# A change to a kernel

A Trainium2 kernel in Tile for eight cores. Each change is traced through the code before it is run; then its result is given, and at the end why.

## The inputs

From the reference program:

~~~python
kernel_name = 'mk_prb_d1_jaxref_r4_11a978'
~~~

The reference program's inputs, by name, type and shape, before any split over the cores:

~~~text
L0_attn_x: bfloat16 [1, 4096, 256]
L0_attn_wq: bfloat16 [256, 256]
L0_attn_wk: bfloat16 [256, 256]
L0_attn_wv: bfloat16 [256, 256]
L0_attn_wgq: bfloat16 [256, 128]
L0_attn_wgk: bfloat16 [256, 128]
L0_attn_wgv: bfloat16 [256, 128]
L0_attn_r_out_w: bfloat16 [128, 256]
L0_attn_gate_local_w: bfloat16 [16, 16]
L0_attn_gate_remote_w: bfloat16 [16, 16]
L0_attn_w_out: bfloat16 [256, 256]
L0_ffn_Wr: bfloat16 [8, 256]
L0_ffn_W1: bfloat16 [8, 1024, 256]
L0_ffn_W2: bfloat16 [8, 256, 1024]
L0_ffn_W3: bfloat16 [8, 1024, 256]
~~~

## The kernel

This version passes the check below. Lines that stand in the diff are not repeated here, as marked.

~~~python
# ... lines 1 to 3 stand in the diff
from concourse import mybir
G = [list(range(8))]
BF = mybir.dt.bfloat16
F32 = mybir.dt.float32
F16 = mybir.dt.float16
AF = mybir.ActivationFunctionType
OP = mybir.AluOpType
AX = mybir.AxisListType
C = 112
NE = 7
def input_shard_spec():
    s = ("core_a", "core_b", "hbm")
# ... lines 16 to 22 stand in the diff
    p = np.arange(128)[:, None]
    f = np.arange(128)[None, :]
    ident = (p == f).astype(np.float32)
    tri = (p <= f).astype(np.float32)
    ones = np.ones((128, 128), np.float32)
    poolm = np.zeros((128, 2), np.float32)
    poolm[:64, 0] = 1 / 64
    poolm[64:, 1] = 1 / 64
    i = np.arange(64)[None, :]
    band = ((p > i) & (p <= i + 64)).astype(np.float32)
    band2 = np.concatenate([band, band], 1)
    cb = np.concatenate([ident, tri, ones, band2, poolm], 1).astype(bf)
    tab = np.zeros((8, 128, 128 + 512), np.float32)
    t = np.arange(512)[None, :]
    for r in range(8):
        b0 = band2.copy()
        if r == 0:
# ... lines 40 to 121 stand in the diff
            for j in range(4):
                T.transpose(t[:, j * 128:(j + 1) * 128], xb[:, j, k * 128:(k + 1) * 128], ident)
            A.copy(xT[:, k, :], t[:])
        wrT = sb.tile([128, 2, 8], BF, name="wrT")
# ... lines 126 to 132 stand in the diff
        for j in range(4):
            for k in range(2):
                T.matmul(lg[:, j * 8:(j + 1) * 8], xT[:, k, j * 128:(j + 1) * 128], wrT[:, k, :], start=(k == 0), stop=(k == 1))
        swr = sb.tile([128, 8], F32, name="swr")
        V.tensor_copy(swr[:], lg[:, 32:40])
        l = sb.tile([128, 4, 8], F32, name="l")
# ... lines 139 to 145 stand in the diff
        oh = sb.tile([128, 4, 7], BF, name="oh")
        rev = cft[:, 9:37].rearrange("p (j e) -> p j e", j=4)
        V.tensor_reduce(mx[:], l[:, :, 1:8], AX.X, OP.max)
        V.tensor_tensor(w_[:], l[:, :, 1:8], mx[:].unsqueeze(2).to_broadcast([128, 4, 7]), OP.is_equal)
# ... lines 150 to 170 stand in the diff
        g0 = sb.tile([128, 4], F32, name="g0")
        ge = sb.tile([128, 4], F32, name="ge")
        ma = sb.tile([128, 4], F32, name="ma")
# ... lines 174 to 324 stand in the diff
                T.matmul(sc[r][64 * eo:64 * eo + 64, :], GKT[32 * r:32 * r + 32, :], GQ[32 * r:32 * r + 32, eo, :], start=True, stop=True)
        pls = []
        for r in range(4):
            pe = sb.tile([128, 512], BF, name=f"pel{r}")
# ... lines 329 to 334 stand in the diff
            t = ps((128, 272))
            for jj in range(2):
                j = jp * 2 + jj
                for r in range(4):
                    T.matmul(t[:, jj * 136 + r * 34:jj * 136 + (r + 1) * 34], pls[r][:, j * 128:(j + 1) * 128],
                             GVx[:, r, :, :].rearrange("p e d -> p (e d)"), start=True, stop=True)
            tv = t[:].rearrange("p (j h d) -> p j h d", j=2, d=17)
            ls = rlsum[:, 2 * jp:2 * jp + 2, :]
            V.tensor_copy(ls, tv[:, :, :, 16])
            rl = wk.tile([128, 2, 8], F32, name="rl2")
            V.reciprocal(rl[:], ls)
# ... lines 346 to 402 stand in the diff
                T.matmul(a[:], wall[0][:, f, k * 128:(k + 1) * 128], own[:, k, :], start=(k == 0), stop=(k == 1))
            for k in range(2):
                T.matmul(b[:], wall[0][:, f, 256 + k * 128:384 + k * 128], own[:, k, :], start=(k == 0), stop=(k == 1))
# ... lines 406 to 422 stand in the diff
                a, b = ps((128, 4 * C)), ps((128, 4 * C))
                for i in range(4):
                    f = q * 4 + i
# ... lines 426 to 445 stand in the diff
            for i in range(2):
                cc.wait_inc(cc.sems[i], 16, acquire=[fin[i]])
        ov = out[0].rearrange("(r j p) d -> p r j d", r=8, p=128)
        for i in range(2):
            for jj in range(2):
                eng = nc.sync if jj == 0 else nc.scalar
                eng.dma_start(out=ov[:, :, 2 * i + jj, :], in_=fin[i][:, :, jj * 256:(jj + 1) * 256])
~~~

## The check

Each version is built for the chip and then run in the instruction-level simulator with its race detector on. The run must end, and the outputs must be finite and agree with the reference within bounds. A version can fail by a data race, a semaphore race, a deadlock, NaN or inf, wrong values, a read of memory that it has not written, or a refusal by the build. The simulator fills memory that was never written with NaN and refuses most reads of bytes that still belong to an earlier tile. Tile gives a tile its slot at its first write; tiles of one tag take their slots in the order in which the code first writes them, while other ready work may be reordered; a deadlock over slots is found when the kernel is built. The race detector takes semaphore waits and drains, with what follows from them, as order. Queue order serves between TensorE's matmuls and transposes, except in the row-tile case below; on another engine it does not order a compute instruction's write after an earlier compute instruction's read, whatever the distance. It also counts as data races, when nothing orders them, two engines on one PSUM bank and 32-partition quadrant, reads included; two matmuls from different row tiles of one tiling mode into one bank and quadrant; and two Pool instructions in which different Q7 cores both read or both write the same 16 partitions, the cores being counted from each operand's start partition. A wait on an engine's compute instruction covers its earlier compute instructions. Most reads of SBUF or PSUM bytes last written under another tensor's name are refused, padding included.

## Change 1, to the kernel above

~~~diff
--- before.py
+++ after.py
@@ -1,3 +1,4 @@
+from contextlib import ExitStack
 import numpy as np
 import ml_dtypes
 import concourse.bass as bass
@@ -16,7 +17,7 @@
     return {
         "L0_ffn_W1": (None, s, None),
         "L0_ffn_W3": (None, s, None),
-        "L0_ffn_W2": (None, None, s),
+        "L0_ffn_W2": (None, s, None),
     }
 def _consts():
     bf = ml_dtypes.bfloat16
@@ -40,82 +41,132 @@
             b0[:64] = 0
         tab[r, :, :128] = b0
         tab[r, :, 128:] = (p % 64) <= (r * 8 + t // 64)
-    ch = np.concatenate([np.broadcast_to(np.arange(C * NE)[None, :], (128, C * NE)), ident, ones], 1).astype(np.float16)
-    cf = np.zeros((128, 2 + NE + 28 + 1), np.float32)
+    cf = np.zeros((128, 46), np.float32)
     cf[:, 0] = 0.25 * ((np.arange(128) % 32) < 16)
     cf[:, 1] = 0.25 * ((np.arange(128) % 32) >= 16)
     cf[:, 2:2 + NE] = np.arange(128)[:, None] + C * np.arange(NE)[None, :]
     cf[:, 9:37] = np.tile(7 - np.arange(7), 4)[None, :]
     cf[:, 37] = -0.5
-    return cb, tab.astype(bf), ch, cf
+    cf[:, 38:46] = (np.arange(128)[:, None] // 16) == np.arange(8)[None, :]
+    return cb, tab.astype(bf), cf
 def kernel(tc, ins, outs):
     nc = tc.nc
     out = outs[0]
     V, A, P_, T = nc.vector, nc.scalar, nc.gpsimd, nc.tensor
     x = ins["L0_attn_x"][0]
-    cb, tab, ch, cf = _consts()
+    cb, tab, cf = _consts()
     cb_d = nc.inline_tensor(cb, name="cb_d")
     tab_d = nc.inline_tensor(tab, name="tab_d")
-    ch_d = nc.inline_tensor(ch, name="ch_d")
     cf_d = nc.inline_tensor(cf, name="cf_d")
     pid = nc.sync.partition_id()
     with tc.sbuf_pool(name="sb", bufs=1) as sb, tc.sbuf_pool(name="wk", bufs=2) as wk, \
             tc.psum_pool(name="ps", bufs=6) as pp, tc.psum_pool(name="pa", bufs=1) as pa:
         def ps(shape=(128, 512), dt=F32):
             return pp.tile(list(shape), dt, name="psb", tag="ps")
-        xb = sb.tile([128, 4, 256], BF, name="xb")
-        xh = sb.tile([64, 256], BF, name="xh")
-        nc.sync.dma_start(out=xb[:], in_=x[bass.ds(pid * 512, 512), :].rearrange("(j p) d -> p j d", p=128))
-        nc.sync.dma_start(out=xh[:], in_=x[bass.ds((pid * 512 + 4032) % 4096, 64), :])
         cbt = sb.tile([128, cb.shape[1]], BF, name="cbt")
         nc.scalar.dma_start(out=cbt[:], in_=cb_d[:, :])
         ident, tri, ones, band, poolm = cbt[:, 0:128], cbt[:, 128:256], cbt[:, 256:384], cbt[:, 384:512], cbt[:, 512:514]
         w13 = sb.tile([128, 2, 8, 256], BF, name="w13", tag="sA")
-        w1, w3 = w13[:, 0], w13[:, 1]
-        w2 = sb.tile([128, 8, 2, 128], BF, name="w2", tag="sB")
-        for s in (slice(0, 1), slice(1, 8)):
-            nc.sync.dma_start(out=w1[:, s], in_=ins["L0_ffn_W1"][s].rearrange("e f d -> f e d"))
-            nc.sync.dma_start(out=w3[:, s], in_=ins["L0_ffn_W3"][s].rearrange("e f d -> f e d"))
-            nc.sync.dma_start(out=w2[:, s], in_=ins["L0_ffn_W2"][s].rearrange("e (b p) f -> p e b f", p=128))
-        cft = sb.tile([128, cf.shape[1]], F32, name="cft")
-        nc.scalar.dma_start(out=cft[:], in_=cf_d[:, :])
-        wr = sb.tile([8, 256], BF, name="wr")
-        nc.scalar.dma_start(out=wr[:], in_=ins["L0_ffn_Wr"][:, :])
+        w2 = sb.tile([128, 2, 1024], BF, name="w2", tag="sB")
+        W1d, W3d = ins["L0_ffn_W1"], ins["L0_ffn_W3"]
+        W2d = ins["L0_ffn_W2"][:, :, :].rearrange("e d f -> (e d) f").rearrange("(g p) f -> p g f", p=128)
+        xb = sb.tile([128, 4, 256], BF, name="xb")
+        xh = sb.tile([64, 256], BF, name="xh")
         wts = {}
-        for nm in ("wq", "wk", "wv", "wgq", "wgk", "wgv", "w_out"):
+        def wload(eng, nm):
             d = ins["L0_attn_" + nm]
             t = sb.tile([128, 2, d.shape[1]], BF, name="t_" + nm)
-            nc.scalar.dma_start(out=t[:], in_=d[:, :].rearrange("(k p) n -> p k n", p=128))
+            eng.dma_start(out=t[:], in_=d[:, :].rearrange("(k p) n -> p k n", p=128))
             wts[nm] = t
-        rout = sb.tile([128, 256], BF, name="rout")
-        nc.gpsimd.dma_start(out=rout[:], in_=ins["L0_attn_r_out_w"][:, :])
-        gw = sb.tile([128, 2, 256], BF, name="gw")
-        for i, nm in enumerate(("gate_local_w", "gate_remote_w")):
-            nc.gpsimd.dma_start(out=gw[:, i, :], in_=ins["L0_attn_" + nm][:, :].rearrange("h d -> (h d)").unsqueeze(0).to_broadcast([128, 256]))
-        cht = sb.tile([128, ch.shape[1]], F16, name="cht")
-        nc.gpsimd.dma_start(out=cht[:], in_=ch_d[:, :])
-        io16, id16, on16 = cht[:, 0:C * NE], cht[:, C * NE:C * NE + 128], cht[:, C * NE + 128:C * NE + 256]
+        nc.scalar.dma_start(out=w13[:, 0, 0], in_=W1d[0])
+        nc.scalar.dma_start(out=w13[:, 1, 0], in_=W3d[0])
+        nc.sync.dma_start(out=xb[:], in_=x[bass.ds(pid * 512, 512), :].rearrange("(j p) d -> p j d", p=128))
+        nc.sync.dma_start(out=xh[:], in_=x[bass.ds((pid * 512 + 4032) % 4096, 64), :])
+        nc.sync.dma_start(out=w2[:, 0], in_=W2d[:, 0])
+        cft = sb.tile([128, cf.shape[1]], F32, name="cft")
+        nc.gpsimd.dma_start(out=cft[:], in_=cf_d[:, :])
+        wr = sb.tile([8, 256], BF, name="wr")
+        nc.gpsimd.dma_start(out=wr[:], in_=ins["L0_ffn_Wr"][:, :])
+        wload(nc.scalar, "wq")
+        wload(nc.scalar, "wk")
+        for s_ in (slice(1, 4), slice(4, 8)):
+            nc.sync.dma_start(out=w13[:, 0, s_], in_=W1d[s_].rearrange("e f d -> f e d"))
+            nc.sync.dma_start(out=w13[:, 1, s_], in_=W3d[s_].rearrange("e f d -> f e d"))
+            if s_.start == 1:
+                wload(nc.sync, "wv")
+                wload(nc.sync, "wgq")
+        nc.sync.dma_start(out=w2[:, 1], in_=W2d[:, 1])
+        gw = sb.tile([128, 2, 2], BF, name="gw")
+        with nc.allow_non_contiguous_dma(reason="tiny gate columns"):
+            for i, nm in enumerate(("gate_local_w", "gate_remote_w")):
+                nc.gpsimd.dma_start(out=gw[:, i, :], in_=ins["L0_attn_" + nm][:, :].rearrange("(k h) d -> (h d) k", k=2))
         tabt = sb.tile([128, 640], BF, name="tabt")
         nc.sync.dma_start(out=tabt[:], in_=tab_d[bass.ds(pid, 1), :, :].rearrange("o p f -> p (o f)"))
         lmask = tabt[:, 128:640]
+        for nm in ("wgk", "wgv", "w_out"):
+            wload(nc.sync, nm)
+        rout = sb.tile([128, 256], BF, name="rout")
+        nc.sync.dma_start(out=rout[:], in_=ins["L0_attn_r_out_w"][:, :])
         st = sb.tile([128, 5, 6], F32, name="st")
         mv = sb.tile([128, 5, 2], F32, name="mv")
         rs = sb.tile([128, 5], F32, name="rs")
         nh = sb.tile([128, 5], F32, name="nh")
         P_.memset(nh[:], -0.5)
-        P_.memset(mv[:], 0.0)
+        P_.memset(mv[:], 1.0)
+        P_.tensor_tensor(rs[:], mv[:, :, 1], nh[:], OP.pow)
+        mine = [sb.tile([128, 768], BF, name=f"mine{e}") for e in range(8)]
+        wall = [sb.tile([128, 8, 768], BF, name=f"wall{e}") for e in range(8)]
+        pl_mine = sb.tile([128, 2, 8], BF, name="pl_mine")
+        pl_all = sb.tile([128, 8, 16], BF, name="pl_all")
+        es = ExitStack()
+        cc = es.enter_context(tc.collective(replica_groups=G, shared_outs=[pl_all[:]] + [w[:] for w in wall], sems=9))
+        es.enter_context(tc.manual_schedule(engines={mybir.EngineType.PE, mybir.EngineType.Activation, mybir.EngineType.DVE}))
+        def w13T(e, evac):
+            t = ps((128, 512), BF)
+            for b in range(2):
+                T.transpose(t[:, b * 128:(b + 1) * 128], w13[:, 0, e, b * 128:(b + 1) * 128], ident)
+                T.transpose(t[:, 256 + b * 128:384 + b * 128], w13[:, 1, e, b * 128:(b + 1) * 128], ident)
+            evac(mine[e][:, 0:512], t[:])
+        def w2T(g, evac):
+            t = ps((128, 8, 4, 32), BF)
+            for f in range(8):
+                T.transpose(t[:, f].rearrange("p e d -> p (e d)"), w2[:, g, f * 128:(f + 1) * 128], ident)
+            for i in range(4):
+                evac(mine[g * 4 + i][:, 512:768].rearrange("p (f d) -> p f d", d=32), t[:, :, i, :])
+        def send(e):
+            cc.remote_dma_broadcast_einops(wall[e][:], mine[e][:], remote_sem=cc.sems[e], repeat="R p f -> S p R f")
+        def w2v(e, f):
+            return wall[e][:, :, 512 + f * 32:544 + f * 32]
+        w13T(0, A.copy)
+        V.bn_stats(st[:, 0, :], xb[:, 0, :])
+        V.bn_stats(st[:, 1, :], xb[:, 1, :])
+        w2T(0, A.copy)
+        send(0)
         for j in range(4):
-            V.bn_stats(st[:, j, :], xb[:, j, :])
+            if j >= 2:
+                V.bn_stats(st[:, j, :], xb[:, j, :])
             V.bn_aggr(mv[:, j, :], st[:, j, :])
         V.bn_stats(st[0:64, 4, :], xh[:])
         V.bn_aggr(mv[0:64, 4, :], st[0:64, 4, :])
-        P_.tensor_scalar(rs[:], mv[:, :, 1], 1e-5, None, OP.add)
+        V.tensor_scalar(rs[:], mv[:, :, 1], 1e-5, None, OP.add)
         P_.tensor_tensor(rs[:], rs[:], nh[:], OP.pow)
-        xn = sb.tile([128, 4, 256], BF, name="xn")
-        xnh = sb.tile([64, 256], BF, name="xnh")
-        for j in range(4):
-            V.tensor_scalar(xn[:, j, :], xb[:, j, :], mv[:, j, 0:1], rs[:, j:j + 1], OP.subtract, OP.mult)
-        V.tensor_scalar(xnh[:], xh[:], mv[0:64, 4, 0:1], rs[0:64, 4:5], OP.subtract, OP.mult)
+        io16 = sb.tile([128, C * NE], F16, name="io16")
+        P_.iota(io16[:], [[1, C * NE]], base=0, channel_multiplier=0, allow_small_or_imprecise_dtypes=True)
+        io16 = io16[:]
+        idon = sb.tile([128, 256], F16, name="idon")
+        P_.tensor_copy(idon[:, 0:128], ident)
+        P_.memset(idon[:, 128:256], 1.0)
+        id16, on16 = idon[:, 0:128], idon[:, 128:256]
+        Vx = sb.tile([128, 8, 16, 17], BF, name="Vx")
+        P_.memset(Vx[:, :, :, 16:17], 1.0)
+        mfull = sb.tile([128, 2, 4, 128], BF, name="mfull")
+        P_.tensor_copy(mfull[:, 0, 1:4, :], band.unsqueeze(1).to_broadcast([128, 3, 128]))
+        P_.tensor_copy(mfull[:, 1, :, :], band.unsqueeze(1).to_broadcast([128, 4, 128]))
+        P_.tensor_copy(mfull[:, 0, 0, :], tabt[:, 0:128])
+        GVx = sb.tile([128, 4, 2, 17], BF, name="GVx")
+        P_.memset(GVx[:], 0.0)
+        P_.memset(GVx[0:64, :, 0, 16:17], 1.0)
+        P_.memset(GVx[64:128, :, 1, 16:17], 1.0)
         xT = sb.tile([128, 2, 512], BF, name="xT")
         for k in range(2):
             t = ps(dt=BF)
@@ -126,7 +177,9 @@
         t = ps((128, 16), BF)
         for k in range(2):
             T.transpose(t[:, k * 8:(k + 1) * 8], wr[:, k * 128:(k + 1) * 128], ident[0:8, 0:8])
-        V.tensor_copy(wrT[:].rearrange("p k e -> p (k e)"), t[:])
+        A.copy(wrT[:].rearrange("p k e -> p (k e)"), t[:])
+        w13T(1, A.copy)
+        send(1)
         lg = ps((128, 64))
         for k in range(2):
             T.matmul(lg[:, 32:40], ones, wrT[:, k, :], start=(k == 0), stop=(k == 1))
@@ -139,7 +192,29 @@
         mb = mv[:, 0:4, 0:1].to_broadcast([128, 4, 8])
         V.tensor_tensor(l[:], mb, swr[:].unsqueeze(1).to_broadcast([128, 4, 8]), OP.mult)
         V.tensor_tensor(l[:], lg[:, 0:32].rearrange("p (j e) -> p j e", j=4), l[:], OP.subtract)
+        xn = sb.tile([128, 4, 256], BF, name="xn")
+        xnh = sb.tile([64, 256], BF, name="xnh")
+        for j in range(4):
+            V.tensor_scalar(xn[:, j, :], xb[:, j, :], mv[:, j, 0:1], rs[:, j:j + 1], OP.subtract, OP.mult)
+        V.tensor_scalar(xnh[:], xh[:], mv[0:64, 4, 0:1], rs[0:64, 4:5], OP.subtract, OP.mult)
         V.tensor_tensor(l[:], l[:], rs[:, 0:4].unsqueeze(2).to_broadcast([128, 4, 8]), OP.mult)
+        xnT = sb.tile([128, 2, 576], BF, name="xnT")
+        own = xnT[:, :, 64:576]
+        for k in range(2):
+            t = ps(dt=BF)
+            for j in range(4):
+                T.transpose(t[:, j * 128:(j + 1) * 128], xn[:, j, k * 128:(k + 1) * 128], ident)
+            V.tensor_copy(xnT[:, k, 64:576], t[:])
+        t = ps((128, 128), BF)
+        for k in range(2):
+            T.transpose(t[:, k * 64:(k + 1) * 64], xnh[:, k * 128:(k + 1) * 128], ident[0:64, 0:64])
+        A.copy(xnT[:, :, 0:64], t[:].rearrange("p (k t) -> p k t", k=2))
+        t = ps((128, 16))
+        for k in range(2):
+            for j in range(4):
+                T.matmul(t[:, k * 8 + 2 * j:k * 8 + 2 * j + 2], xn[:, j, k * 128:(k + 1) * 128], poolm, start=True, stop=True)
+        A.copy(pl_mine[:].rearrange("p k c -> p (k c)"), t[:])
+        cc.remote_dma_broadcast_einops(pl_all[:], pl_mine[:].rearrange("p k c -> p (k c)"), remote_sem=cc.sems[8], repeat="R p f -> S p R f")
         mx = sb.tile([128, 4], F32, name="mx")
         m2 = sb.tile([128, 4], F32, name="m2")
         w_ = sb.tile([128, 4, 7], F32, name="w_")
@@ -150,21 +225,10 @@
         V.tensor_tensor(w_[:], w_[:], rev, OP.mult)
         V.tensor_reduce(m2[:], w_[:], AX.X, OP.max)
         V.tensor_tensor(oh[:], rev, m2[:].unsqueeze(2).to_broadcast([128, 4, 7]), OP.is_equal)
-        pc = ps((128, 32))
-        T.matmul(pc[:, 0:28], tri, oh[:].rearrange("p j e -> p (j e)"), start=True, stop=False, skip_group_check=True)
-        for i in range(3):
-            n = 3 - i
-            T.matmul(pc[:, 7 * (i + 1):28].rearrange("p (j e) -> p j e", e=7), ones, oh[:, i:i + 1, :].to_broadcast([128, n, 7]),
-                     start=False, stop=(i == 2), skip_group_check=True)
         pos = sb.tile([128, 4], F32, name="pos")
         kb = sb.tile([128, 4], F32, name="kb")
         key = sb.tile([128, 4], F32, name="key")
-        V.tensor_tensor(w_[:], pc[:, 0:28].rearrange("p (j e) -> p j e", j=4), oh[:], OP.mult)
-        V.tensor_reduce(pos[:], w_[:], AX.X, OP.add)
         V.tensor_scalar(kb[:], m2[:], -float(C), float(7 * C - 1), OP.mult, OP.add)
-        V.tensor_scalar(key[:], pos[:], float(C), 1200.0, OP.is_gt, OP.mult)
-        V.tensor_tensor(key[:], key[:], pos[:], OP.add)
-        V.tensor_tensor(key[:], key[:], kb[:], OP.add)
         gx = sb.tile([128, 4, 8], F32, name="gx")
         pz = sb.tile([128, 4], F32, name="pz")
         pt = sb.tile([128, 4], F32, name="pt")
@@ -174,151 +238,141 @@
         V.tensor_tensor(ma[:], mx[:], l[:, :, 0], OP.max)
         P_.tensor_tensor(gx[:], l[:], ma[:].unsqueeze(2).to_broadcast([128, 4, 8]), OP.subtract)
         P_.tensor_tensor(pt[:], mx[:], ma[:], OP.subtract)
+        Qeo = sb.tile([128, 2, 2, 512], BF, name="Qeo")
+        KT = sb.tile([128, 2, 576], BF, name="KT")
+        def qk(hh):
+            t = ps()
+            for k in range(2):
+                T.matmul(t[:], wts["wq"][:, k, hh * 128:(hh + 1) * 128], own[:, k, :], start=(k == 0), stop=(k == 1))
+            for eo in range(2):
+                A.activation(Qeo[:, hh, eo, :], t[:], AF.Identity, scale=cft[:, eo:eo + 1])
+            for lo, hi in ((0, 320), (320, 576)):
+                t = ps((128, hi - lo))
+                for k in range(2):
+                    T.matmul(t[:], wts["wk"][:, k, hh * 128:(hh + 1) * 128], xnT[:, k, lo:hi], start=(k == 0), stop=(k == 1))
+                V.tensor_copy(KT[:, hh, lo:hi], t[:])
+        def vproj(n2):
+            t = ps()
+            for i in range(2):
+                n = n2 * 2 + i
+                for k in range(2):
+                    T.matmul(t[:, i * 256:(i + 1) * 256], xnT[:, k, 64 * n:64 * n + 128], wts["wv"][:, k, :], start=(k == 0), stop=(k == 1))
+            V.tensor_copy(Vx[:, 2 * n2:2 * n2 + 2, :, 0:16], t[:].rearrange("p (n h d) -> p n h d", n=2, h=16))
+        def scores(bh, hh):
+            sc = [ps() for _ in range(4)]
+            for i in range(4):
+                n = bh * 4 + i
+                for r in range(4):
+                    T.matmul(sc[r][:, i * 128:(i + 1) * 128].rearrange("p (e q) -> p e q", e=2), KT[32 * r:32 * r + 32, hh, 64 * n:64 * n + 128],
+                             Qeo[32 * r:32 * r + 32, hh, :, 64 * n:64 * n + 64], start=True, stop=True)
+            pes = []
+            for r in range(4):
+                pe = wk.tile([128, 4, 2, 64], BF, name="pe", tag="pe", bufs=6)
+                A.activation(pe[:].rearrange("p n e q -> p (n e q)"), sc[r][:], AF.Exp)
+                V.tensor_tensor(pe[:].rearrange("p n e q -> p n (e q)"), pe[:].rearrange("p n e q -> p n (e q)"), mfull[:, bh], OP.mult)
+                pes.append(pe)
+            return pes
+        def pvmm(bh, hh, pes, pv):
+            for r in range(4):
+                for i in range(4):
+                    n = bh * 4 + i
+                    for eo in range(2):
+                        h = hh * 8 + r * 2 + eo
+                        T.matmul(pv[64 * (n % 2):64 * (n % 2) + 64, i // 2, h * 17:h * 17 + 17], pes[r][:, i, eo, :], Vx[:, n, h, :],
+                                 start=True, stop=True)
+        att = sb.tile([128, 4, 256], BF, name="att")
+        lsum = sb.tile([128, 4, 16], F32, name="lsum")
+        gts = sb.tile([128, 4, 2, 16], F32, name="gts")
+        def pvfin(bh, pv):
+            pvv = pv[:, :, 0:272].rearrange("p j (h d) -> p j h d", d=17)
+            ls = lsum[:, 2 * bh:2 * bh + 2, :]
+            V.tensor_copy(ls, pvv[:, :, :, 16])
+            rl = wk.tile([128, 2, 16], F32, name="rl")
+            V.reciprocal(rl[:], ls)
+            V.tensor_tensor(rl[:], rl[:], gts[:, 2 * bh:2 * bh + 2, 0, :], OP.mult)
+            for jj in range(2):
+                V.tensor_tensor(att[:, 2 * bh + jj, :].rearrange("p (h d) -> p h d", d=16), pvv[:, jj, :, 0:16],
+                                rl[:, jj, :].unsqueeze(2).to_broadcast([128, 16, 16]), OP.mult)
+        qk(0)
+        w13T(2, A.copy)
+        send(2)
+        p00 = scores(0, 0)
+        pc = ps((128, 32))
+        T.matmul(pc[:, 0:28], tri, oh[:].rearrange("p j e -> p (j e)"), start=True, stop=False, skip_group_check=True)
+        for i in range(3):
+            n = 3 - i
+            T.matmul(pc[:, 7 * (i + 1):28].rearrange("p (j e) -> p j e", e=7), ones, oh[:, i:i + 1, :].to_broadcast([128, n, 7]),
+                     start=False, stop=(i == 2), skip_group_check=True)
         A.activation(gx[:], gx[:], AF.Exp)
         A.activation(pt[:], pt[:], AF.Exp)
+        qk(1)
+        V.tensor_tensor(w_[:], pc[:, 0:28].rearrange("p (j e) -> p j e", j=4), oh[:], OP.mult)
+        V.tensor_reduce(pos[:], w_[:], AX.X, OP.add)
+        V.tensor_scalar(key[:], pos[:], float(C), 1200.0, OP.is_gt, OP.mult)
+        V.tensor_tensor(key[:], key[:], pos[:], OP.add)
+        V.tensor_tensor(key[:], key[:], kb[:], OP.add)
+        p01 = scores(0, 1)
+        for n2 in range(4):
+            vproj(n2)
+        G2 = sb.tile([128, 2, 2, 8], BF, name="G2")
+        for hh in range(2):
+            for i in range(2):
+                P_.tensor_tensor(G2[:, hh, i, :], cft[:, 38:46], gw[:, i, hh:hh + 1].to_broadcast([128, 8]), OP.mult)
+        t = ps((128, 4, 2, 16))
+        for j in range(4):
+            for hh in range(2):
+                for eo in range(2):
+                    T.matmul(t[:, j, :, hh * 8:hh * 8 + 8], Qeo[:, hh, eo, j * 128:(j + 1) * 128], G2[:, hh, :, :],
+                             start=(eo == 0), stop=(eo == 1))
+        A.activation(gts[:], t[:], AF.Tanh, scale=2.0)
+        P_.tensor_scalar(gts[:], gts[:], 0.5, 0.5, OP.mult, OP.add)
         V.tensor_reduce(pz[:], gx[:], AX.X, OP.add)
         V.reciprocal(pz[:], pz[:])
         P_.tensor_tensor(g0[:], gx[:, :, 0], pz[:], OP.mult)
         P_.tensor_tensor(ge[:], pt[:], pz[:], OP.mult)
         P_.tensor_tensor(pz[:], g0[:], ge[:], OP.add)
         P_.tensor_scalar(pz[:], pz[:], 1e-9, None, OP.max)
+        pv = pa.tile([128, 2, 512], F32, name="pv", tag="acc")
+        pvmm(0, 0, p00, pv)
+        w13T(3, A.copy)
+        send(3)
+        p10 = scores(1, 0)
+        pvmm(0, 1, p01, pv)
+        pvfin(0, pv)
+        GQ = sb.tile([128, 2, 512], BF, name="GQ")
+        t = ps()
+        for k in range(2):
+            T.matmul(t[:], wts["wgq"][:, k, :], own[:, k, :], start=(k == 0), stop=(k == 1))
+        for eo in range(2):
+            A.activation(GQ[:, eo, :], t[:], AF.Identity, scale=cft[:, eo:eo + 1])
+        cc.wait_inc(cc.sems[8], 16, acquire=[pl_all[:]])
+        plc = sb.tile([128, 2, 64], BF, name="plc")
+        P_.tensor_copy(plc[:].rearrange("p k (r c) -> p k r c", c=8), pl_all[:].rearrange("p r (k c) -> p k r c", c=8))
+        p11 = scores(1, 1)
         V.reciprocal(pz[:], pz[:])
         P_.tensor_tensor(g0[:], g0[:], pz[:], OP.mult)
         P_.tensor_tensor(ge[:], ge[:], pz[:], OP.mult)
-        mine = [sb.tile([128, 768], BF, name=f"mine{e}") for e in range(8)]
-        wall = [sb.tile([128, 8, 768], BF, name=f"wall{e}") for e in range(8)]
-        pl_mine = sb.tile([128, 2, 8], BF, name="pl_mine")
-        pl_all = sb.tile([128, 8, 16], BF, name="pl_all")
-        for e in range(8):
-            t = ps((128, 768), BF)
-            for b in range(2):
-                T.transpose(t[:, b * 128:(b + 1) * 128], w1[:, e, b * 128:(b + 1) * 128], ident)
-                T.transpose(t[:, 256 + b * 128:384 + b * 128], w3[:, e, b * 128:(b + 1) * 128], ident)
-                T.transpose(t[:, 512 + b * 128:640 + b * 128], w2[:, e, b, :], ident)
-            if e % 2 == 0:
-                V.tensor_copy(mine[e][:], t[:])
-            else:
-                A.copy(mine[e][:], t[:])
-        t = ps((128, 16))
-        for k in range(2):
-            for j in range(4):
-                T.matmul(t[:, k * 8 + 2 * j:k * 8 + 2 * j + 2], xn[:, j, k * 128:(k + 1) * 128], poolm, start=True, stop=True)
-        V.tensor_copy(pl_mine[:].rearrange("p k c -> p (k c)"), t[:])
-        with tc.collective(replica_groups=G, shared_outs=[pl_all[:]] + [w[:] for w in wall], sems=9) as cc:
-            def send(e):
-                cc.remote_dma_broadcast_einops(wall[e][:], mine[e][:], remote_sem=cc.sems[e], repeat="R p f -> S p R f")
-            send(0)
-            cc.remote_dma_broadcast_einops(pl_all[:], pl_mine[:].rearrange("p k c -> p (k c)"), remote_sem=cc.sems[8], repeat="R p f -> S p R f")
-            for e in range(1, 8):
-                send(e)
-            cc.wait_inc(cc.sems[8], 16, acquire=[pl_all[:]])
-            for e in range(8):
-                cc.wait_inc(cc.sems[e], 16, acquire=[wall[e][:]])
-        xnT = sb.tile([128, 2, 576], BF, name="xnT")
-        for k in range(2):
-            t = ps(dt=BF)
-            for j in range(4):
-                T.transpose(t[:, j * 128:(j + 1) * 128], xn[:, j, k * 128:(k + 1) * 128], ident)
-            V.tensor_copy(xnT[:, k, 64:576], t[:])
-        t = ps((128, 128), BF)
-        for k in range(2):
-            T.transpose(t[:, k * 64:(k + 1) * 64], xnh[:, k * 128:(k + 1) * 128], ident[0:64, 0:64])
-        V.tensor_copy(xnT[:, :, 0:64], t[:].rearrange("p (k t) -> p k t", k=2))
-        own = xnT[:, :, 64:576]
-        Qeo = sb.tile([128, 2, 8, 2, 64], BF, name="Qeo")
-        KT = sb.tile([128, 2, 576], BF, name="KT")
-        for hh in range(2):
-            t = ps()
-            for k in range(2):
-                T.matmul(t[:], wts["wq"][:, k, hh * 128:(hh + 1) * 128], own[:, k, :], start=(k == 0), stop=(k == 1))
-            for eo in range(2):
-                A.activation(Qeo[:, hh, :, eo, :], t[:].rearrange("p (n q) -> p n q", n=8), AF.Identity, scale=cft[:, eo:eo + 1])
-            for lo, hi in ((0, 320), (320, 576)):
-                t = ps((128, hi - lo))
-                for k in range(2):
-                    T.matmul(t[:], wts["wk"][:, k, hh * 128:(hh + 1) * 128], xnT[:, k, lo:hi], start=(k == 0), stop=(k == 1))
-                V.tensor_copy(KT[:, hh, lo:hi], t[:])
-        Vx = sb.tile([128, 8, 16, 17], BF, name="Vx")
-        P_.memset(Vx[:, :, :, 16:17], 1.0)
-        for n2 in range(4):
-            t = ps()
-            for i in range(2):
-                n = n2 * 2 + i
-                for k in range(2):
-                    T.matmul(t[:, i * 256:(i + 1) * 256], xnT[:, k, 64 * n:64 * n + 128], wts["wv"][:, k, :], start=(k == 0), stop=(k == 1))
-            V.tensor_copy(Vx[:, 2 * n2:2 * n2 + 2, :, 0:16], t[:].rearrange("p (n h d) -> p n h d", n=2, h=16))
-        GQ = sb.tile([128, 2, 512], BF, name="GQ")
-        t = ps()
-        for k in range(2):
-            T.matmul(t[:], wts["wgq"][:, k, :], own[:, k, :], start=(k == 0), stop=(k == 1))
-        for eo in range(2):
-            A.activation(GQ[:, eo, :], t[:], AF.Identity, scale=cft[:, eo:eo + 1])
-        Wg = sb.tile([128, 2, 32], BF, name="Wg")
-        gtmp = sb.tile([128, 2, 2, 256], F32, name="gtmp", tag="sC")
-        gred = sb.tile([128, 2, 32], F32, name="gred")
-        for i in range(2):
-            P_.tensor_tensor(gtmp[:, :, i, :], wts["wq"][:], gw[:, i, :].unsqueeze(1).to_broadcast([128, 2, 256]), OP.mult)
-        V.tensor_reduce(gred[:].rearrange("p k h -> p (k h)"), gtmp[:].rearrange("p k i (h d) -> p (k i h) d", d=16), AX.X, OP.add)
-        P_.tensor_copy(Wg[:], gred[:])
-        gts = sb.tile([128, 4, 32], F32, name="gts")
-        t = ps((128, 128))
+        S = sb.tile([128, 4, C * NE], BF, name="S")
+        dg = sb.tile([128, 4, 128], F16, name="dg")
         for j in range(4):
-            for k in range(2):
-                T.matmul(t[:, j * 32:(j + 1) * 32], own[:, k, j * 128:(j + 1) * 128], Wg[:, k, :], start=(k == 0), stop=(k == 1))
-        A.activation(gts[:].rearrange("p j h -> p (j h)"), t[:], AF.Tanh, scale=0.5)
-        P_.tensor_scalar(gts[:], gts[:], 0.5, 0.5, OP.mult, OP.add)
-        mfull = sb.tile([128, 2, 4, 128], BF, name="mfull")
-        P_.tensor_copy(mfull[:, 0, 0, :], tabt[:, 0:128])
-        P_.tensor_copy(mfull[:, 0, 1:4, :], band.unsqueeze(1).to_broadcast([128, 3, 128]))
-        P_.tensor_copy(mfull[:, 1, :, :], band.unsqueeze(1).to_broadcast([128, 4, 128]))
-        att = sb.tile([128, 4, 256], BF, name="att")
-        lsum = sb.tile([128, 4, 16], F32, name="lsum")
-        for bh in range(2):
-            pv = pa.tile([128, 2, 512], F32, name="pv", tag="acc")
-            for hh in range(2):
-                sc = [ps() for _ in range(4)]
-                for i in range(4):
-                    n = bh * 4 + i
-                    for r in range(4):
-                        T.matmul(sc[r][:, i * 128:(i + 1) * 128], KT[32 * r:32 * r + 32, hh, 64 * n:64 * n + 128],
-                                 Qeo[32 * r:32 * r + 32, hh, n, :, :].rearrange("p e q -> p (e q)"), start=True, stop=True)
-                for r in range(4):
-                    pe = wk.tile([128, 4, 2, 64], BF, name="pe", tag="pe", bufs=5)
-                    A.activation(pe[:].rearrange("p n e q -> p (n e q)"), sc[r][:], AF.Exp)
-                    V.tensor_tensor(pe[:].rearrange("p n e q -> p n (e q)"), pe[:].rearrange("p n e q -> p n (e q)"), mfull[:, bh], OP.mult)
-                    for i in range(4):
-                        n = bh * 4 + i
-                        for eo in range(2):
-                            h = hh * 8 + r * 2 + eo
-                            T.matmul(pv[64 * (n % 2):64 * (n % 2) + 64, i // 2, h * 17:h * 17 + 17], pe[:, i, eo, :], Vx[:, n, h, :],
-                                     start=True, stop=True)
-            pvv = pv[:, :, 0:272].rearrange("p j (h d) -> p j h d", d=17)
-            ls = lsum[:, 2 * bh:2 * bh + 2, :]
-            V.tensor_copy(ls, pvv[:, :, :, 16])
-            rl = wk.tile([128, 2, 16], F32, name="rl")
-            V.reciprocal(rl[:], ls)
-            V.tensor_tensor(rl[:], rl[:], gts[:, 2 * bh:2 * bh + 2, 0:16], OP.mult)
-            for jj in range(2):
-                V.tensor_tensor(att[:, 2 * bh + jj, :].rearrange("p (h d) -> p h d", d=16), pvv[:, jj, :, 0:16],
-                                rl[:, jj, :].unsqueeze(2).to_broadcast([128, 16, 16]), OP.mult)
-        plc = sb.tile([128, 2, 64], BF, name="plc")
-        V.tensor_copy(plc[:].rearrange("p k (r c) -> p k r c", c=8), pl_all[:].rearrange("p r (k c) -> p k r c", c=8))
+            V.tensor_scalar(S[:, j, :], io16, key[:, j:j + 1], None, OP.is_equal)
+            V.tensor_scalar(dg[:, j, :], id16, key[:, j:j + 1], None, OP.mult)
         GKT = sb.tile([128, 64], BF, name="GKT")
-        t = ps((128, 64))
-        for k in range(2):
-            T.matmul(t[:], wts["wgk"][:, k, :], plc[:, k, :], start=(k == 0), stop=(k == 1))
-        V.tensor_copy(GKT[:], t[:])
-        GVx = sb.tile([128, 4, 2, 17], BF, name="GVx")
-        P_.memset(GVx[:], 0.0)
-        P_.memset(GVx[0:64, :, 0, 16:17], 1.0)
-        P_.memset(GVx[64:128, :, 1, 16:17], 1.0)
-        t = ps((128, 128))
+        t = ps((128, 256))
+        for k in range(2):
+            T.matmul(t[:, 0:64], wts["wgk"][:, k, :], plc[:, k, :], start=(k == 0), stop=(k == 1))
         for eo in range(2):
             for k in range(2):
-                T.matmul(t[64 * eo:64 * eo + 64, :], plc[:, k, :], wts["wgv"][:, k, :], start=(k == 0), stop=(k == 1))
+                T.matmul(t[64 * eo:64 * eo + 64, 128:256], plc[:, k, :], wts["wgv"][:, k, :], start=(k == 0), stop=(k == 1))
+        V.tensor_copy(GKT[:], t[:, 0:64])
         for eo in range(2):
             V.tensor_copy(GVx[64 * eo:64 * eo + 64, :, eo, 0:16],
-                          t[64 * eo:64 * eo + 64, :].rearrange("p (r e d) -> p r e d", e=2, d=16)[:, :, eo, :])
+                          t[64 * eo:64 * eo + 64, 128:256].rearrange("p (r e d) -> p r e d", e=2, d=16)[:, :, eo, :])
+        w2T(1, V.tensor_copy)
+        w13T(4, V.tensor_copy)
+        send(4)
+        pv = pa.tile([128, 2, 512], F32, name="pv", tag="acc")
+        pvmm(1, 0, p10, pv)
         sc = [ps() for _ in range(4)]
         for r in range(4):
             for eo in range(2):
@@ -329,6 +383,17 @@
             A.activation(pe[:], sc[r][:], AF.Exp)
             V.tensor_tensor(pe[:], pe[:], lmask, OP.mult)
             pls.append(pe)
+        pvmm(1, 1, p11, pv)
+        pvfin(1, pv)
+        xg = sb.tile([128, 2, C * NE], BF, name="xg", tag="sC")
+        HC = C * NE // 2
+        def gather(k, hf, evac):
+            t = ps((128, HC))
+            for j in range(4):
+                T.matmul(t[:], xn[:, j, k * 128:(k + 1) * 128], S[:, j, hf * HC:(hf + 1) * HC], start=(j == 0), stop=(j == 3))
+            evac(xg[:, k, hf * HC:(hf + 1) * HC], t[:])
+        gather(0, 0, A.copy)
+        gather(1, 0, A.copy)
         rem = sb.tile([128, 4, 128], BF, name="rem")
         rlsum = sb.tile([128, 4, 8], F32, name="rlsum")
         for jp in range(2):
@@ -346,57 +411,54 @@
             for jj in range(2):
                 V.tensor_tensor(rem[:, 2 * jp + jj, :].rearrange("p (h d) -> p h d", d=16), tv[:, jj, :, 0:16],
                                 rl[:, jj, :].unsqueeze(2).to_broadcast([128, 8, 16]), OP.mult)
+        w13T(5, A.copy)
+        send(5)
+        gather(0, 1, A.copy)
+        gather(1, 1, A.copy)
+        w13T(6, A.copy)
+        send(6)
+        w13T(7, A.copy)
+        send(7)
+        for e in range(8):
+            cc.wait_inc(cc.sems[e], 16, acquire=[wall[e][:]])
         remT = sb.tile([128, 512], BF, name="remT")
-        t = ps(dt=BF)
-        for j in range(4):
-            T.transpose(t[:, j * 128:(j + 1) * 128], rem[:, j, :], ident)
-        A.copy(remT[:], t[:])
-        for jp in range(2):
-            t = ps()
-            for jj in range(2):
-                j = jp * 2 + jj
-                T.matmul(t[:, jj * 256:(jj + 1) * 256], remT[:, j * 128:(j + 1) * 128], rout[:], start=True, stop=True)
-            rg = wk.tile([128, 2, 16, 16], BF, name="rg")
-            for jj in range(2):
-                V.tensor_tensor(rg[:, jj], t[:, jj * 256:(jj + 1) * 256].rearrange("p (h d) -> p h d", d=16),
-                                gts[:, 2 * jp + jj, 16:32].unsqueeze(2).to_broadcast([128, 16, 16]), OP.mult)
-            V.tensor_tensor(att[:, 2 * jp:2 * jp + 2, :], att[:, 2 * jp:2 * jp + 2, :], rg[:].rearrange("p j h d -> p j (h d)"), OP.add)
         attT = sb.tile([128, 2, 512], BF, name="attT")
-        for k in range(2):
-            t = ps(dt=BF)
-            for j in range(4):
-                T.transpose(t[:, j * 128:(j + 1) * 128], att[:, j, k * 128:(k + 1) * 128], ident)
-            A.copy(attT[:, k, :], t[:])
         base = sb.tile([128, 4, 256], F32, name="base", tag="sB")
-        for jp in range(2):
-            t = ps()
-            for jj in range(2):
-                j = jp * 2 + jj
+        def tail_attn(step):
+            if step == 0:
+                t = ps(dt=BF)
+                for j in range(4):
+                    T.transpose(t[:, j * 128:(j + 1) * 128], rem[:, j, :], ident)
+                V.tensor_copy(remT[:], t[:])
+            elif step == 1:
+                for jp in range(2):
+                    t = ps()
+                    for jj in range(2):
+                        j = jp * 2 + jj
+                        T.matmul(t[:, jj * 256:(jj + 1) * 256], remT[:, j * 128:(j + 1) * 128], rout[:], start=True, stop=True)
+                    rg = wk.tile([128, 2, 16, 16], BF, name="rg")
+                    for jj in range(2):
+                        V.tensor_tensor(rg[:, jj], t[:, jj * 256:(jj + 1) * 256].rearrange("p (h d) -> p h d", d=16),
+                                        gts[:, 2 * jp + jj, 1, :].unsqueeze(2).to_broadcast([128, 16, 16]), OP.mult)
+                    V.tensor_tensor(att[:, 2 * jp:2 * jp + 2, :], att[:, 2 * jp:2 * jp + 2, :], rg[:].rearrange("p j h d -> p j (h d)"), OP.add)
+            elif step == 2:
                 for k in range(2):
-                    T.matmul(t[:, jj * 256:(jj + 1) * 256], attT[:, k, j * 128:(j + 1) * 128], wts["w_out"][:, k, :], start=(k == 0), stop=(k == 1))
-            V.tensor_tensor(base[:, 2 * jp:2 * jp + 2, :], t[:].rearrange("p (j d) -> p j d", j=2), xb[:, 2 * jp:2 * jp + 2, :], OP.add)
-        S = sb.tile([128, 4, C * NE], BF, name="S")
-        dg = sb.tile([128, 4, 128], F16, name="dg")
-        for j in range(4):
-            V.tensor_scalar(S[:, j, :], io16, key[:, j:j + 1], None, OP.is_equal)
-            V.tensor_scalar(dg[:, j, :], id16, key[:, j:j + 1], None, OP.mult)
-        xg = sb.tile([128, 2, C * NE], BF, name="xg", tag="sC")
-        HC = C * NE // 2
-        for k in range(2):
-            for hf in range(2):
-                t = ps((128, HC))
-                for j in range(4):
-                    T.matmul(t[:], xn[:, j, k * 128:(k + 1) * 128], S[:, j, hf * HC:(hf + 1) * HC], start=(j == 0), stop=(j == 3))
-                A.copy(xg[:, k, hf * HC:(hf + 1) * HC], t[:])
-        t = ps((C, 512))
-        for j in range(4):
-            T.matmul(t[:, j * 128:(j + 1) * 128], on16[:, 0:C], dg[:, j, :], start=True, stop=True)
+                    t = ps(dt=BF)
+                    for j in range(4):
+                        T.transpose(t[:, j * 128:(j + 1) * 128], att[:, j, k * 128:(k + 1) * 128], ident)
+                    V.tensor_copy(attT[:, k, :], t[:])
+            elif step == 3:
+                for jp in range(2):
+                    t = ps()
+                    for jj in range(2):
+                        j = jp * 2 + jj
+                        for k in range(2):
+                            T.matmul(t[:, jj * 256:(jj + 1) * 256], attT[:, k, j * 128:(j + 1) * 128], wts["w_out"][:, k, :], start=(k == 0), stop=(k == 1))
+                    V.tensor_tensor(base[:, 2 * jp:2 * jp + 2, :], t[:].rearrange("p (j d) -> p j d", j=2), xb[:, 2 * jp:2 * jp + 2, :], OP.add)
+        h0 = sb.tile([128, 8, 512], BF, name="h0", tag="sA")
         krow = sb.tile([C, 512], F16, name="krow")
-        V.tensor_copy(krow[:], t[:])
         ST = sb.tile([C, NE, 512], BF, name="ST")
-        for e in range(NE):
-            V.tensor_scalar(ST[:, e, :], krow[:], cft[0:C, 2 + e:3 + e], None, OP.is_equal)
-        h0 = sb.tile([128, 8, 512], BF, name="h0", tag="sA")
+        tail_attn(0)
         for f in range(8):
             a, b = ps(), ps()
             for k in range(2):
@@ -406,17 +468,25 @@
             sa = wk.tile([128, 512], BF, name="sa", tag="sa", bufs=3)
             A.activation(sa[:], a[:], AF.Silu)
             V.tensor_tensor(h0[:, f, :], b[:], sa[:], OP.mult)
+            if f in (1, 3, 5):
+                tail_attn((f + 1) // 2)
+            if f == 6:
+                t = ps((C, 512))
+                for j in range(4):
+                    T.matmul(t[:, j * 128:(j + 1) * 128], on16[:, 0:C], dg[:, j, :], start=True, stop=True)
+                A.copy(krow[:], t[:])
         for jp in range(2):
             t = ps()
             for jj in range(2):
                 j = jp * 2 + jj
                 for f in range(8):
-                    T.matmul(t[:, jj * 256:(jj + 1) * 256], h0[:, f, j * 128:(j + 1) * 128], wall[0][:, f, 512:768], start=(f == 0), stop=(f == 7))
+                    T.matmul(t[:, jj * 256:(jj + 1) * 256], h0[:, f, j * 128:(j + 1) * 128], w2v(0, f), start=(f == 0), stop=(f == 7))
             for jj in range(2):
                 j = jp * 2 + jj
                 V.scalar_tensor_tensor(base[:, j, :], t[:, jj * 256:(jj + 1) * 256], g0[:, j:j + 1], base[:, j, :], OP.mult, OP.add)
         acc = pa.tile([128, 4, 256], F32, name="acc", tag="acc")
-        for e in range(NE):
+        hs = {}
+        def up(e):
             W = wall[e + 1]
             h = wk.tile([128, 8, C], BF, name="h", tag="h", bufs=2)
             for q in range(2):
@@ -426,20 +496,35 @@
                     for dst, o in ((a, 0), (b, 256)):
                         for k in range(2):
                             T.matmul(dst[:, i * C:(i + 1) * C], W[:, f, o + k * 128:o + (k + 1) * 128], xg[:, k, e * C:(e + 1) * C], start=(k == 0), stop=(k == 1))
-                sa = wk.tile([128, 4 * C], BF, name="sa2", tag="sa2", bufs=3)
+                sa = wk.tile([128, 4 * C], BF, name="sa2", tag="sa", bufs=3)
                 A.activation(sa[:], a[:], AF.Silu)
                 V.tensor_tensor(h[:, q * 4:(q + 1) * 4, :].rearrange("p f c -> p (f c)"), b[:], sa[:], OP.mult)
+            V.tensor_scalar(ST[:, e, :], krow[:], cft[0:C, 2 + e:3 + e], None, OP.is_equal)
+            hs[e] = h
+        ys = {}
+        def down(e):
             y = ps((C, 256))
             for f in range(8):
-                T.matmul(y[:], h[:, f, :], W[:, f, 512:768], start=(f == 0), stop=(f == 7))
+                T.matmul(y[:], hs[e][:, f, :], w2v(e + 1, f), start=(f == 0), stop=(f == 7))
             ysb = wk.tile([C, 256], BF, name="ysb", tag="ysb", bufs=2)
             A.copy(ysb[:], y[:])
+            ys[e] = ysb
+        def comb(e):
             for j in range(4):
-                T.matmul(acc[:, j, :], ST[:, e, j * 128:(j + 1) * 128], ysb[:], start=(e == 0 and j % 2 == 0), stop=(e == NE - 1), skip_group_check=True)
+                T.matmul(acc[:, j, :], ST[:, e, j * 128:(j + 1) * 128], ys[e][:], start=(e == 0 and j % 2 == 0), stop=(e == NE - 1), skip_group_check=True)
+        up(0)
+        for e in range(NE):
+            if e + 1 < NE:
+                up(e + 1)
+            down(e)
+            if e:
+                comb(e - 1)
+        comb(NE - 1)
         ob = [sb.tile([128, 2, 256], BF, name=f"ob{i}") for i in range(2)]
         fin = [wall[1 + i][:, :, 0:512] for i in range(2)]
         for j in range(4):
             V.scalar_tensor_tensor(ob[j // 2][:, j % 2, :], acc[:, j, :], ge[:, j:j + 1], base[:, j, :], OP.mult, OP.add)
+        es.close()
         with tc.collective(replica_groups=G, shared_outs=fin, sems=2) as cc:
             for i in range(2):
                 cc.remote_dma_broadcast_einops(fin[i], ob[i][:].rearrange("p j d -> p (j d)"), remote_sem=cc.sems[i], repeat="R p f -> S p R f")
~~~

### Trace

1. Hunks in the diff's order.
- The import adds `ExitStack`. The W2 shard moves to axis 1, which gives 32 rows per expert.
- `cf` grows to 46 columns, and `ch` is replaced by the Pool-built `io16` and `idon`.
- The loads are reordered. `w2` becomes `[128, 2, 1024]`, and `gw` becomes `[128, 2, 2]`.
- One collective stays open through the body, together with `tc.manual_schedule` for PE, Activation and DVE. `w13T`, `w2T` and `send` are spread over the body.
- `xnT` and the pooled values move ahead of the routing work.
- Attention is split into `qk`, `vproj`, `scores`, `pvmm` and `pvfin`. The `pe` tag has 6 slots, tag `ps` has 6 banks, and tag `acc` has 2 banks.
- The gates are computed from `Qeo` and `G2`.
- The landmark part, the gather and `tail_attn` are interleaved. The expert loop is pipelined as `up`, `down` and `comb`.

2. Is the new W2 layout consistent? The shard is `[8, 32, 1024]`. `"(g p) f -> p g f"` turns 256 rows into g = 0..1 with p = 32·i + d, so expert e = 4g + i. `w2T` transposes 128-column block f into `t[:, f]`, then copies `t[:, :, i, :]` into columns 512 to 767 of `mine[4g+i]`. `w2v(e, f)` reads `wall[e][:, :, 512+32f : 544+32f]`, which is 8 cores × 32 = 256 columns in order R, d. That matches the sharding of d, and the values hold.

3. Do the PSUM shapes fit? The `w2T` tile is 8·4·32·2 = 2048 bytes, one bank. The `w13T` tile is 1024 bytes, and `HC` = 392 fp32 is 1568 bytes. `pv` takes two banks, as does `acc` at 4·256·4 = 4096 bytes. Tag `ps` takes six, so the total is eight banks.

4. Is the gate algebra right? `Qeo` holds 0.25·q split over even and odd heads, and the two eo matmuls sum the halves. `A.activation(gts[:], t[:], AF.Tanh, scale=2.0)` therefore gives tanh(0.5·q·g). The following `0.5, 0.5` makes a sigmoid. `cft[:, 38:46]` selects p//16 == h, and `gw` holds row (h d) for half k. The result lands at `hh*8`, as `gts[..., 0, :]` expects.

5. Are any bytes read before a write? `mv` is set to 1.0 everywhere, so column 4 of partitions 64 to 127 is defined for the `pow`. The first `pow` on `rs` is overwritten by `V.tensor_scalar(rs[:], ...)`. `GVx` is zeroed in full before its parts are written. `Vx` has column 16 from Pool and 0:16 from `vproj`. `idon` is filled in both halves. `h0` on `sA` follows `w13T(7)`, and `base` on `sB` follows `w2T(1)`. No unwritten read shows.

6. Which Pool operands are new? Among others, `G2` reads `cft` and `gw` in SBUF, and `plc` reads `pl_all` after `cc.wait_inc(cc.sems[8], 16, acquire=[pl_all[:]])`. The PSUM page bars Pool from PSUM. None of these touches it, because Activation copies `pl_mine` out of PSUM before sending.

7. Now the `pe` slots. The old loop used each `pe` immediately: exp, mult, then PV matmuls. The new `scores` returns four tiles and leaves them live. The order in the code is `p00 = scores(0, 0)`, then `qk(1)`, then `p01 = scores(0, 1)`, then `vproj(n2)` four times, then the gates, then `pvmm(0, 0, p00, pv)`.
 - `scores(0, 0)` writes pe0 to pe3 into slots 0 to 3.
 - `scores(0, 1)`, r = 0 and 1, writes pe4 and pe5 into slots 4 and 5.
 - r = 2 writes pe6 by `A.activation(pe..., sc[r][:], AF.Exp)`. There are `bufs=6`, so slot 0 must be given back by pe0.
 Who reads pe0 last? `pvmm(0, 0, p00, pv)`, r = 0, with `pes[r][:, i, eo, :]` as the stationary operand.

8. Can that `pvmm` run before pe6 is written? It also reads `Vx[:, n, h, :]` for n = 0 to 3. Columns 0:16 come from `V.tensor_copy(Vx[:, 2 * n2:2 * n2 + 2, :, 0:16], ...)` in `vproj(0)` and `vproj(1)`. That copy stands after `scores(0, 1)` in the code. `scores(0, 1)` contains, on the same engine, `V.tensor_tensor(pe..., mfull[:, bh], OP.mult)` for r = 2, which reads pe6.
 If DVE issues in code order, the chain is:
 - the DVE mult of pe6 waits for the Activation exp of pe6;
 - that exp waits for the slot of pe0;
 - pe0 waits for the PE matmuls of `pvmm(0, 0)`;
 - those wait for the DVE copy into `Vx`;
 - that copy stands behind the mult of pe6 on DVE.
 This closes a cycle.

9. Does anything let the copy go ahead? The body runs under `tc.manual_schedule(engines={PE, Activation, DVE})`. Read by its name, this keeps the written order on exactly the three engines in the cycle. Its implementation is not printed. Under free reordering, the `vproj` copies would be ready and could pass the blocked mult.

10. Does PSUM add a second cycle? With pe6 and pe7 unwritten, `sc[2]` and `sc[3]` hold two of the six `ps` banks. The four `vproj` tiles fill the other four. The gate tile `t = ps((128, 4, 2, 16))` then needs a seventh, and its write precedes `pvmm(0, 0)` on PE. The banks free only by DVE copies behind pe6's mult, or by Activation's exps of pe6 and pe7. PE is therefore stuck one step earlier too, for the same reason.

11. Do the later uses of the tag share this? At `p10 = scores(1, 0)`, p01 holds four slots, p00's are free, and two slots serve r = 0 and 1. The third tile needs p01[0], which `pvmm(0, 1, p01, pv)` frees. PE reaches that call after only the score matmuls, and its operands `Vx` and p01 are already finished. This resolves. `scores(1, 1)` resolves only if `pvmm(1, 0, p10, pv)` is reachable. Before it PE needs the `wgk`/`wgv` tile, whose evacuations `V.tensor_copy(GKT[:], ...)` and `GVx` sit behind p11's mults on DVE, as do those of `w2T(1, V.tensor_copy)` and `w13T(4, V.tensor_copy)`. With p11's r = 2 and 3 stuck, two banks are held and three more are wanted. That is five of six, so PE reaches `pvmm(1, 0)` and frees p10. No cycle arises there.

12. The rest, briefly. `comb` runs in order e = 0..6 with `start` only at e = 0 and j even, one per `acc` bank. `up(e+1)` before `down(e)` keeps two `h` tiles in two slots. `ysb` has two slots, and `comb(e-1)` follows `down(e)`, which fits. `krow` is written at f == 6, before the first `ST`.

13. Weighing. The layout, the algebra and the later slots hold. The fault that stands is the six-slot `pe` tag with eight tiles written before the first release, where that release depends on a DVE copy placed after the blocked DVE mult. Given fixed order on DVE it is certain and independent of timing, and it would be found as a slot deadlock when the kernel is built. What remains uncertain is how strictly `manual_schedule` holds code order. The forecast is a deadlock in `scores(0, 1)`.

Verdict before the run: it deadlocks (chance of passing: 24 in 100).

### Result

The version deadlocked.

~~~text
concourse.bass_interp.DeadlockException: Deadlock detected!
Tile pe_433 (needed by I-434, InstActivation from kernel.py::271) is waiting for a slot of tag 'pe' (without tag= or offset=, a tile's tag is its name) of pool 'wk' (bufs=6); all of that tag's slots are held by pe_370, pe_373, pe_376, pe_379, pe_427, pe_430.
Tile psb_468 (needed by I-469, InstMatmult from kernel.py::325) is waiting for a slot of tag 'ps' of pool 'ps' (bufs=6); all of that tag's slots are held by psb_409, psb_410, psb_439, psb_445, psb_451, psb_457.
If the tiles on a line above must be live at the same time, raise bufs= for their tag or give some of them another tag.
Core 0, ins I-435, InstTensorTensor from kernel.py::272 deadlocked waiting for instruction I-434, InstActivation from kernel.py::271 to complete in instruction I-435
Core 0, ins I-437, InstActivation from kernel.py::271 deadlocked waiting for instruction I-434, InstActivation from kernel.py::271 to start in instruction I-437
Core 0, ins I-438, InstTensorTensor from kernel.py::272 deadlocked waiting for instruction I-437, InstActivation from kernel.py::271 to complete in instruction I-438
Core 0, ins I-438, InstTensorTensor from kernel.py::272 deadlocked waiting for instruction I-435, InstTensorTensor from kernel.py::272 to start in instruction I-438
Core 0, ins I-444, InstTensorCopy from kernel.py::260 deadlocked waiting for instruction I-438, InstTensorTensor from kernel.py::272 to start in instruction I-444
Core 0, ins I-450, InstTensorCopy from kernel.py::260 deadlocked waiting for instruction I-444, InstTensorCopy from kernel.py::260 to start in instruction I-450
Core 0, ins I-456, InstTensorCopy from kernel.py::260 deadlocked waiting for instruction I-450, InstTensorCopy from kernel.py::260 to start in instruction I-456
Core 0, ins I-470, InstMatmult from kernel.py::325 deadlocked waiting for instructi
~~~

## Trying a fix

Steps 7 to 10 found this fault: pe_433 is the third tile of `scores(0, 1)`, the six holders of tag 'pe' precede it, and psb_468 is the gate tile. Two four-tile sets overlap, also at `scores(1, 1)`, so the tag needs eight slots, which keeps the intended order.

~~~diff
--- before.py
+++ after.py
@@ -268,5 +268,5 @@
             pes = []
             for r in range(4):
-                pe = wk.tile([128, 4, 2, 64], BF, name="pe", tag="pe", bufs=6)
+                pe = wk.tile([128, 4, 2, 64], BF, name="pe", tag="pe", bufs=8)
                 A.activation(pe[:].rearrange("p n e q -> p (n e q)"), sc[r][:], AF.Exp)
                 V.tensor_tensor(pe[:].rearrange("p n e q -> p n (e q)"), pe[:].rearrange("p n e q -> p n (e q)"), mfull[:, bh], OP.mult)
~~~

Each `scores` call now finds four slots free in code order, so `sc` drains and tag 'ps' never exceeds six live banks. The patch adds 2048 bytes per partition. Relative to the passing kernel, the change dropped tag 'sa2' (2688) and shrank `gw` by 1016 while adding one `pe` slot (1024), so space should hold. The remaining risk is a race or wrong value that the deadlock hid, likely around the collective now held open; a pass is favoured. Chance of passing: 77 in 100.

The patched version passed the check.

The pass confirms that eight slots end the deadlock, that the space holds and that no hidden race or wrong value showed in the check; the patched version was not run on a chip. The patch cures the fault for the check and adds no order. It gives up 2048 bytes per partition and keeps the whole change. The same line also serves `scores(1, 1)`, so no other place needs mending. Six slots at that later call were not run alone.

## Why change 1 failed

The deciding rule is in the message and in the check's terms: a tile waits at its first write for a slot of its tag, and when all of that tag's slots are held for readers that the fixed engine order keeps behind that write, none comes free. Before the change, each `pe` went through exp, mask and PV matmuls in one loop trip, with `Vx` filled earlier in the code, so `bufs=5` was enough.

On a chip. The build stops while the instructions are being ordered, so no program exists and nothing reaches a chip.

The trace in hindsight. Steps 7 and 8 decided it, and step 10 counted the banks rightly; the message bears out both. Step 9 rested on reading `manual_schedule` by its name. The message settles that doubt here, since DVE instructions are shown waiting for earlier ones to start. The bank jam is part of the same cycle: the patched version passes with `ps` still at six banks. Step 11's count for the later stretch with six slots was not tested, because the patched version has eight there too.

To carry over. When a change under `manual_schedule` separates tiles' writers from their readers, count the tiles of the tag written before the last reader of the first of them, which frees its slot. Then check whether that reader, or an instruction that it waits for, directly or through others, is queued behind a write or use of the tile that lacks a slot.
